# A change to a kernel

A Trainium2 kernel in raw Bass. Each change is traced through the code before it is run; then its result is given, and at the end why.

## The inputs

From the reference program:

~~~python
kernel_name = 'mk_hybrid_d4_jaxref_r8_c849c6'
~~~

The reference program's inputs, by name, type and shape:

~~~text
L0_attn_a_x: float32 [2, 1024, 128]
L0_attn_a_Wq: float32 [128, 128]
L0_attn_a_bq: float32 [128]
L0_attn_a_Wk: float32 [128, 128]
L0_attn_a_bk: float32 [128]
L0_attn_a_Wv: float32 [128, 128]
L0_attn_a_bv: float32 [128]
L0_attn_a_Wo: float32 [128, 128]
L0_attn_a_bo: float32 [128]
L0_attn_b_Wq: float32 [128, 128]
L0_attn_b_Wk: float32 [128, 32]
L0_attn_b_Wv: float32 [128, 32]
L0_attn_b_Wo: float32 [128, 128]
L0_ffn_w1: float32 [128, 512]
L0_ffn_b1: float32 [512]
L0_ffn_w2: float32 [512, 128]
L0_ffn_b2: float32 [128]
L1_attn_a_ln1_w: float32 [128]
L1_attn_a_ln1_b: float32 [128]
L1_attn_a_conv_w: float32 [128, 1, 4]
L1_attn_a_conv_b: float32 [128]
L1_attn_a_qk_w: float32 [128, 128]
L1_attn_a_v_w: float32 [128, 128]
L1_attn_a_g_w: float32 [128, 128]
L1_attn_a_g_b: float32 [128]
L1_attn_a_o_w: float32 [128, 128]
L1_attn_a_onorm_w: float32 [128]
L1_attn_a_onorm_b: float32 [128]
L1_attn_a_gamma_attn: float32 [16, 1, 1]
L1_attn_a_ln2_w: float32 [128]
L1_attn_a_ln2_b: float32 [128]
L1_attn_a_gate_w: float32 [512, 128]
L1_attn_a_up_w: float32 [512, 128]
L1_attn_a_down_w: float32 [128, 512]
L1_attn_a_gamma1: float32 [128]
L1_attn_a_gamma2: float32 [128]
L1_attn_b_Wq: float32 [128, 128]
L1_attn_b_bq: float32 [128]
L1_attn_b_Wk: float32 [128, 128]
L1_attn_b_bk: float32 [128]
L1_attn_b_Wv: float32 [128, 128]
L1_attn_b_bv: float32 [128]
L1_attn_b_Wo: float32 [128, 128]
L1_attn_b_bo: float32 [128]
L1_ffn_wqkv: float32 [2, 128, 1536]
L1_ffn_q_scale: float32 [2, 64]
L1_ffn_k_scale: float32 [2, 64]
L1_ffn_wo: float32 [2, 512, 128]
L1_ffn_ln_g: float32 [2, 128]
L1_ffn_ln_b: float32 [2, 128]
L1_ffn_w1: float32 [2, 128, 682]
L1_ffn_b1: float32 [2, 682]
L1_ffn_w2: float32 [2, 341, 128]
L1_ffn_b2: float32 [2, 128]
L2_attn_a_Wq: float32 [128, 128]
L2_attn_a_bq: float32 [128]
L2_attn_a_Wk: float32 [128, 128]
L2_attn_a_bk: float32 [128]
L2_attn_a_Wv: float32 [128, 128]
L2_attn_a_bv: float32 [128]
L2_attn_a_Wo: float32 [128, 128]
L2_attn_a_bo: float32 [128]
L2_attn_b_ln_g: float32 [128]
L2_attn_b_ln_b: float32 [128]
L2_attn_b_sq_w: float32 [128, 128]
L2_attn_b_sq_b: float32 [128]
L2_attn_b_srw_w: float32 [128, 128]
L2_attn_b_srw_b: float32 [128]
L2_attn_b_res_scale: float32 [1]
L2_attn_b_in_proj_w: float32 [128, 512]
L2_attn_b_conv_w: float32 [256, 4]
L2_attn_b_conv_b: float32 [256]
L2_attn_b_x_proj_w: float32 [256, 40]
L2_attn_b_dt_w: float32 [8, 256]
L2_attn_b_dt_b: float32 [256]
L2_attn_b_A_log: float32 [256, 16]
L2_attn_b_D: float32 [256]
L2_attn_b_out_proj_w: float32 [256, 128]
L2_ffn_W_fc: float32 [512, 128]
L2_ffn_ln_w: float32 [512]
L2_ffn_ln_b: float32 [512]
L2_ffn_W_proj: float32 [128, 512]
L3_attn_a_Wq: float32 [8, 128, 128]
L3_attn_a_bq: float32 [8, 128]
L3_attn_a_Wk: float32 [8, 128, 128]
L3_attn_a_bk: float32 [8, 128]
L3_attn_a_Wv: float32 [8, 128, 128]
L3_attn_a_bv: float32 [8, 128]
L3_attn_a_Wo: float32 [8, 128, 128]
L3_attn_a_bo: float32 [8, 128]
L3_attn_a_g1: float32 [8, 128]
L3_attn_a_be1: float32 [8, 128]
L3_attn_a_g2: float32 [8, 128]
L3_attn_a_be2: float32 [8, 128]
L3_attn_a_W1: float32 [8, 128, 512]
L3_attn_a_c1: float32 [8, 512]
L3_attn_a_W2: float32 [8, 512, 128]
L3_attn_a_c2: float32 [8, 128]
L3_attn_a_gf: float32 [128]
L3_attn_a_bef: float32 [128]
L3_attn_b_theta_log: float32 [64]
L3_attn_b_nu_log: float32 [64]
L3_attn_b_gamma_log: float32 [64]
L3_attn_b_B_re: float32 [64, 128]
L3_attn_b_B_im: float32 [64, 128]
L3_attn_b_C_re: float32 [128, 64]
L3_attn_b_C_im: float32 [128, 64]
L3_attn_b_D: float32 [128]
L3_ffn_ln1_scale: float32 [128]
L3_ffn_ln1_shift: float32 [128]
L3_ffn_wq: float32 [128, 128]
L3_ffn_wk: float32 [128, 128]
L3_ffn_wv: float32 [128, 128]
L3_ffn_wo: float32 [128, 128]
L3_ffn_bo: float32 [128]
L3_ffn_ln2_scale: float32 [128]
L3_ffn_ln2_shift: float32 [128]
L3_ffn_gate_w: float32 [128, 8]
L3_ffn_w1: float32 [8, 128, 256]
L3_ffn_w2: float32 [8, 128, 256]
L3_ffn_w3: float32 [8, 256, 128]
~~~

## The kernel

This version passes the check below. Parts that the changes do not touch are left out, as marked.

~~~python
import numpy as np
import concourse.bass as bass
from concourse import mybir
from contextlib import ExitStack
F32 = mybir.dt.float32
BF16 = mybir.dt.bfloat16
I32 = mybir.dt.int32
ACT = mybir.ActivationFunctionType
ALU = mybir.AluOpType
AX = mybir.AxisListType
PLAN = ["L0a", "L0f", "L0b", "L0f", "L1a", "L1f0", "L1f1", "L1b", "L1f0", "L1f1", "L2a", "L2f", "L2m", "L2f",
        "L3a0", "L3a1", "L3a2", "L3a3", "L3a4", "L3a5", "L3a6", "L3a7", "L3f", "L3l", "L3f"]
# ... lines 13 to 17 left out
TERMS = [(0, 0), (0, 1), (1, 0), (1, 1), (0, 2), (2, 0)]
# ... lines 19 to 35 left out
def half_arrays():
# ... lines 37 to 41 left out
    pad = np.zeros((128, 4096), np.float32)
    pad[0:3] = 1
    return [("I", np.eye(128)), ("LOWQ", np.where(k <= i, 0, NEG)), ("LOWK", np.where(i <= k, 0, NEG)),
            ("BAND", np.where(band, 0, NEG)), ("BAND0", np.where(band & (own | (i >= 64)), 0, NEG)), ("EXP8", three(np.kron(np.eye(16), np.ones((1, 8))))),
            ("EXP64", three(np.kron(np.eye(8), np.ones((1, 64))))), ("J8", three(np.eye(8))), ("J32", three(np.eye(32)))], pad
# ... lines 47 to 129 left out
            o = np.zeros((384, 128), a.dtype)
            o[:HID] = a
            return kt(o)
        out = [("q", 512, lambda: w()[:, :512]), ("k", 512, lambda: w()[:, 512:1024]),
               ("v", 512, lambda: w()[:, 1024:]), ("wo", 512, lambda: kt(i[p + "wo"][l])),
               ("w1", 768, w1), ("w2", 384, w2), ("b1", 6, b1), ("b2", 1, lambda: col(i[p + "b2"][l])),
               ("lg", 1, lambda: col(i[p + "ln_g"][l])), ("lb", 1, lambda: col(i[p + "ln_b"][l])),
               ("sq", 1, lambda: two(i[p + "q_scale"][l])), ("sqs", 1, lambda: two(i[p + "q_scale"][l][s64])),
               ("sk", 1, lambda: two(i[p + "k_scale"][l])), ("sks", 1, lambda: two(i[p + "k_scale"][l][s64]))]
        return out + [(n, 1024, (lambda t=t: t)) for n, t in zip(("tqc", "tqs", "tkc", "tks"), xpos_tables())]
    if sec in ("L1b", "L2a"):
        p = {"L1b": "L1_attn_b_", "L2a": "L2_attn_a_"}[sec]
        o = {"L1b": HEADS, "L2a": np.arange(128)}[sec]
        return [("wq", 128, lambda: i[p + "Wq"].T[:, o]), ("wk", 128, lambda: i[p + "Wk"].T[:, o]), ("wv", 128, lambda: i[p + "Wv"].T),
                ("wo", 128, lambda: i[p + "Wo"].T), ("bv", 128, lambda: rows(i[p + "bv"][None, :])),
                ("bq", 1, lambda: col(i[p + "bq"][o])), ("bk", 1, lambda: col(i[p + "bk"][o])), ("bo", 1, lambda: col(i[p + "bo"]))]
    if sec == "L2f":
        p = "L2_ffn_"
        return [("wf", 512, lambda: i[p + "W_fc"].T), ("wp", 512, lambda: kt(i[p + "W_proj"].T)),
                ("w", 4, lambda: col(i[p + "ln_w"])), ("b", 4, lambda: col(i[p + "ln_b"]))]
    if sec == "L2m":
        p = "L2_attn_b_"
        out = [("sq_w", 128, lambda: i[p + "sq_w"]), ("srw_w", 128, lambda: i[p + "srw_w"]), ("in", 512, lambda: i[p + "in_proj_w"]),
               ("xp", 80, lambda: kt(i[p + "x_proj_w"])), ("dtw", 256, lambda: rows(i[p + "dt_w"])),
               ("out", 256, lambda: kt(i[p + "out_proj_w"])), ("cw", 8, lambda: kt(i[p + "conv_w"])),
               ("al", 32, lambda: kt(i[p + "A_log"])), ("rs", 1, lambda: np.broadcast_to(i[p + "res_scale"][None, :], (128, 1)))]
        for n, c in (("ln_g", 1), ("ln_b", 1), ("sq_b", 1), ("srw_b", 1), ("conv_b", 2), ("dt_b", 2), ("D", 2)):
            out.append((n, c, lambda n=n: col(i[p + n])))
        return out
    if sec.startswith("L3a"):
        p, l = "L3_attn_a_", int(sec[-1])
        out = lin_attn(p, i, l) + [("w1", 512, lambda: i[p + "W1"][l]), ("w2", 512, lambda: kt(i[p + "W2"][l])),
                                   ("c1", 4, lambda: col(i[p + "c1"][l]))]
        for n in ("g1", "be1", "g2", "be2", "c2"):
            out.append((n, 1, lambda n=n: col(i[p + n][l])))
        return out + [(n, 1, lambda n=n: col(i[p + n])) for n in ("gf", "bef")]
    if sec == "L3f":
        p = "L3_ffn_"
        out = [(n, 128, lambda n=n: i[p + n][:, HEADS]) for n in ("wq", "wk")]
        out += [(n, 128, lambda n=n: i[p + n]) for n in ("wv", "wo")]
        out += [("gate", 8, lambda: i[p + "gate_w"]), ("w1", 2048, lambda: i[p + "w1"].transpose(1, 0, 2).reshape(128, 2048)),
                ("w2", 2048, lambda: i[p + "w2"].transpose(1, 0, 2).reshape(128, 2048)),
                ("w3", 2048, lambda: i[p + "w3"].reshape(16, 128, 128).transpose(1, 0, 2).reshape(128, 2048))]
        return out + [(n, 1, lambda n=n: col(i[p + n])) for n in ("bo", "ln1_scale", "ln1_shift", "ln2_scale", "ln2_shift")]
    if sec == "L3l":
        p = "L3_attn_b_"
        two = lambda n: np.concatenate([i[p + n], i[p + n]])[:, None]
        return [("b", 128, lambda: np.concatenate([i[p + "B_re"].T, i[p + "B_im"].T], 1)),
                ("bs", 128, lambda: np.concatenate([i[p + "B_im"].T, i[p + "B_re"].T], 1)),
                ("ca", 128, lambda: np.concatenate([i[p + "C_re"].T, i[p + "C_im"].T], 0)),
                ("cb", 128, lambda: np.concatenate([i[p + "C_im"].T, i[p + "C_re"].T], 0)),
                ("th", 1, lambda: two("theta_log")), ("nu", 1, lambda: two("nu_log")), ("ga", 1, lambda: two("gamma_log")),
                ("D", 1, lambda: col(i[p + "D"]))]
    raise KeyError(sec)
def places(plan):
    at, where = 0, {}
    for sec in ["CST"] + plan:
        if sec in where:
            continue
        begin, names = at, {}
        for n, c, _ in layout(sec, None):
            names[n] = (at - begin, c)
            at += c
        where[sec] = (begin, at - begin, names)
    return where, at
class Flag:
    def __init__(self, flags, name):
        self.flags, self.name, self.line, self.at = flags, name, None, {}
    def up(self, key=None, by=1):
        self.line = self.flags.line_of(self.name)
        self.line[1] += by
        self.at[key] = self.newest()
        return (self.line[0], by)
    def also(self, key):
        self.at[key] = self.newest()
    def on(self, key):
        return (None, 0) if COUNTING[0] else self.at[key]
# ... lines 207 to 213 stand in the diff
    def __getattr__(self, name):
        if name not in self.all:
            self.all[name] = Flag(self, name)
        return self.all[name]
    def line_of(self, name):
        called = name if name in LINES else name.split("_")[0] + "_" + self.engine
        if called not in self.lines:
            self.lines[called] = [self.ctx.enter_context(self.nc.semaphore(called)), 0]
        return self.lines[called]
    def restart(self):
        for line in self.lines.values():
            line[1] = 0
class Counter:
    def __getattr__(self, name):
        return self.same
    def same(self, *a, **k):
        return self
class Waits:
    def __init__(self, e):
        self.e, self.seen = e, {}
    def wait_ge(self, sem, value):
        if self.seen.get(id(sem), 0) < value:
            self.seen[id(sem)] = value
            self.e.wait_ge(sem, value)
def deal(places, items):
    return {item: places[n % len(places)] for n, item in enumerate(items)}
def drain(steps):
    for _ in steps:
        pass
def attention_units(causal):
    return [(k, qc, kti, nk) for k in range(8) for qc in range(2) for nk in [4 * qc + 4 if causal else 8] for kti in range(nk)]
def attention_order(causal):
    units = attention_units(causal)
    pairs = [(k, i, rr, k0) for k in range(8) for i in range(8) for rr in range(2)
             for k0 in range(0, 128 * (i + 1) if causal else 1024, 512)]
    wide = lambda p: (min(512, 128 * (p[1] + 1) - p[3]) if causal else 512) + 90
    halves = 2 * len(units)
    rate = sum(wide(p) for p in pairs) / halves
    begin = {}
    for n, (k, qc, kti, nk) in enumerate(units):
        begin.setdefault((k, qc), 2 * n)
    lead, total = 0, 0
    for p in pairs:
        total += wide(p)
        lead = max(lead, total - rate * (begin[p[0], p[1] // 4] - 7))
    out, waiting, taken = [], [], [0]
    def put(kind, banks, *args):
        out.append((kind, taken[0]) + args)
        taken[0] += banks
    def settle(now):
        for item in sorted([x for x in waiting if x[0] <= now], key=lambda x: x[0]):
            waiting.remove(item)
            put(*item[1:])
    issued, n = 0, 0
    def maxima(until, now):
        nonlocal issued, n
        while n < len(pairs) and issued + wide(pairs[n]) / 2 <= until:
            k, i, rr, k0 = pairs[n]
            put("max", 2, *pairs[n])
            issued += wide(pairs[n])
            n += 1
            if i % 2 and rr and (n == len(pairs) or pairs[n][0:3] != (k, i, rr)):
                waiting.append((now + 4, "rows", 1, k, i))
            if now < 0:
                now += 1
                settle(now)
    maxima(lead, -1000)
    rest = [x[0] for x in waiting]
    for z, x in enumerate(list(waiting)):
        waiting[z] = (x[0] - max(rest) + 4,) + x[1:]
    for h in range(halves):
        u, p2 = divmod(h, 2)
        maxima(lead + rate * (h + 1), h)
        put("front", 0, u, p2)
        if p2 and u:
            put("back", 0, u - 1)
# ... lines 290 to 305 left out
def program(nc, plan, wall, half, pad, xin, out):
    where, _ = places(plan)
    ctx = ExitStack()
    with ctx:
# ... lines 310 to 315 left out
        AR = sb("AR", 12 * 2048 + 1024)
# ... lines 317 to 324 left out
        F = Flags(nc, ctx)
        x_done = [F.x0, F.x1, F.x2, F.x3]
        w_in = [F.w_in0, F.w_in1]
        swap_in = [F.swap_in0, F.swap_in1, F.swap_in2, F.swap_in3]
        qk_in = [F.qk_in0, F.qk_in1, F.qk_in2]
# ... lines 330 to 348 left out
        def x_ready(s, c):
            if s < 0:
                return F.x_in.on("x")
            if plan[s] == "L1f0":
                return F.geglu_x.on((s, c))
            return x_done[c].on(s)
        def mm(e, o, *pairs):
            for n, (l, r) in enumerate(pairs):
# ... lines 357 to 450 left out
        def head_pe(e, w, s):
            drain(ln_pe(e, w, s, X, lambda c: [x_ready(s - 1, c)], ALL, LA, LB))
# ... lines 453 to 458 left out
        def parts3(e, w, parts, f, rest):
            e.tensor_copy(parts[0], f).then_inc(*F.dve_step.up())
            w.wait_ge(*F.dve_step.newest())
            e.tensor_tensor(rest, f, parts[0], ALU.subtract).then_inc(*F.dve_step.up())
            w.wait_ge(*F.dve_step.newest())
            e.tensor_copy(parts[1], rest).then_inc(*F.dve_step.up())
            w.wait_ge(*F.dve_step.newest())
            return e.tensor_tensor(parts[2], rest, parts[1], ALU.subtract)
# ... lines 467 to 587 left out
        def la_act(e, w, k, W, chunks, banks, own):
            pairs, bs, at = la_places(k, chunks, banks)
            f, x, qe, qr, num, rows = la_slots(chunks, own)
            for n, i in enumerate(pairs):
# ... lines 592 to 700 left out
        def mlp_act(e, w, k, b1, chunks, banks, own):
            at, h = mlp_places(chunks, banks), mlp_slots(chunks, own)
            for n, c in enumerate(list(chunks) + [None]):
# ... lines 704 to 725 left out
                if m != 1:
                    yield
            yield
            w.wait_ge(*free[banks[0]])
            w.wait_ge(*F.mlp_gelu.on((k, c, 3)))
            mm(e, bank(banks[0]), *[(w2[:, ts_(m)], slot_of(own[m])) for m in range(4)]).then_inc(*F.mlp_down.up((k, c)))
            free[banks[0]] = added(c)
            yield
        def narrow_act(e, w, k, b1, c, banks, own):
            for m in range(4):
                w.wait_ge(*F.mlp_up.on((k, c, m)))
                e.activation(slot_of(own[m]), bank(banks[m % 2]), ACT.Gelu, bias=b1[:, m:m + 1]).then_inc(*F.mlp_gelu.up((k, c, m)))
                if m != 1:
                    yield
            yield
            yield
        def narrow_dve(e, w, k, c, banks, add):
            for _ in range(4):
                yield
            w.wait_ge(*F.mlp_down.on((k, c)))
            add(e, w, c, bank(banks[0]))
            yield
        def add_x(s, b):
            def add(e, w, c, p):
                if b is None:
                    e.tensor_tensor(X[:, cs(c)], p, X[:, cs(c)], ALU.add).then_inc(*x_done[c].up(s))
                else:
                    stt(e, X[:, cs(c)], p, b, X[:, cs(c)], ALU.add, ALU.add).then_inc(*x_done[c].up(s))
            return add
        def x_added(s):
            return lambda c: x_done[c].on(s)
        def normal(k):
            return lambda c: F.ln_out.on((k, c))
        def l0a_pe(e, w, s, W):
            drain(la_pe(e, w, s, big(0), normal(s), W, ALL, LATE, OWN8, s, x_added(s)))
        def l0a_act(e, w, s, W):
            drain(la_act(e, w, s, W, ALL, LATE, OWN8))
        def l0a_dve(e, w, s, W):
            drain(la_dve(e, w, s, W, ALL, LATE, OWN8, add_x(s, W("bo"))))
        def l0a_pool(e, w, s, W):
            w.wait_ge(*x_ready(s - 1, 3))
            e.memset(LAV[:, :, 128:129], 1.0).then_inc(*F.la_ones.up(s))
        def l0f_pe(e, w, s, W):
            drain(mlp_pe(e, w, s, big(0), normal(s), W("w1"), W("w2"), ALL, LATE, OWN8, x_added(s)))
        def l0f_act(e, w, s, W):
            drain(mlp_act(e, w, s, W("b1"), ALL, LATE, OWN8))
        def l0f_dve(e, w, s, W):
            drain(mlp_dve(e, w, s, ALL, LATE, add_x(s, W("b2"))))
        def l0f_pool(e, w, s, W):
            pass
        QP = [AR[:, 2048 + 1024 * i:3072 + 1024 * i].bitcast(BF16) for i in range(3)]
        KP = [AR[:, 5120 + 1024 * i:6144 + 1024 * i].bitcast(BF16) for i in range(3)]
        Q5 = [AR[:, 12288 + 1024 * z:13312 + 1024 * z].bitcast(BF16).rearrange("p (r t) -> p r t", r=2) for z in range(3)]
        K5 = [AR[:, 15360 + 1024 * z:16384 + 1024 * z].bitcast(BF16).rearrange("p (r t) -> p r t", r=2) for z in range(3)]
        VA = AR[:, 8192:8192 + 16 * 168]
        ATTT = AR[:, 18432:20480]
        ATT = AR[:, 23552:25600].rearrange("p (t n) -> p t n", n=128)
        PR = [AR[:, 20480 + 1024 * r:21504 + 1024 * r] for r in range(3)] + [AR[:, 11264:12288]]
        MB = [MBT[:, 512 * r:512 * r + 512].rearrange("p (n g m) -> p n g m", n=4, g=2) for r in range(2)]
        MF = [SM[:, 64 + 64 * r:96 + 64 * r] for r in range(3)]
        def ring(k):
            return k % 3
        def split_act(e, w, k, n, parts, c, f, bias):
            e.activation(parts[0][:, cs(c)], f, ACT.Identity, bias=bias).then_inc(*F.split_high.up((k, n)))
        def split_dve(e, w, k, n, parts, c, f, bias):
            rest = slot(5 + n % 3)
            if n >= 3:
                w.wait_ge(*F.split_low.on((k, n - 3)))
            w.wait_ge(*F.split_high.on((k, n)))
            stt(e, rest, f, bias, parts[0][:, cs(c)], ALU.add, ALU.subtract).then_inc(*F.split_rest.up((k, n)))
            w.wait_ge(*F.split_rest.on((k, n)))
            e.tensor_copy(parts[1][:, cs(c)], rest).then_inc(*F.split_middle.up((k, n)))
        def split_pool(e, w, k, n, parts, c):
            w.wait_ge(*F.split_middle.on((k, n)))
            e.tensor_tensor(parts[2][:, cs(c)], slot(5 + n % 3), parts[1][:, cs(c)], ALU.subtract).then_inc(*F.split_low.up((k, n)))
        def pads_sp(e, w, s):
            for c in ALL:
                w.wait_ge(*x_ready(s - 1, c))
            for z in range(3):
                for g in range(2):
                    e.dma_start(Q5[z][64 * g:64 * g + 3, :, :], pad[3:6, 0:2048]).then_inc(*qk_in[z].up(("pad", s, g, 0), 16))
                    e.dma_start(K5[z][64 * g:64 * g + 3, :, :], pad[0:3, 0:2048]).then_inc(*qk_in[z].up(("pad", s, g, 1), 16))
        def fetch_sp(e, w, s, k):
            z, b, a = k % 3, k // 4, k % 4
            if k >= 3:
                w.wait_ge(*F.at_score.on((s, "end", k - 3)))
# ... lines 812 to 822 stand in the diff
                if kind == "max":
                    k, i, rr, k0 = args
                    z, wide = k % 3, (128 * (i + 1) if causal else 1024)
# ... lines 826 to 831 stand in the diff
                        w.wait_ge(*free[p])
                        t = e.matmul(bank(p, m), l, r, start=True, stop=not diag)
                        if not diag:
                            t.then_inc(*F.at_scores_max.up((s, k, i, rr, k0, g)))
                    if diag:
                        for g in range(2):
                            e.matmul(bank(ring(n + g))[:, m - 128:m], H["I"], H["LOWQ"], start=False, stop=True).then_inc(
                                *F.at_scores_max.up((s, k, i, rr, k0, g)))
                    for g in range(2):
                        free[ring(n + g)] = F.at_max.on((s, k, i, rr, k0, g))
                if kind == "rows":
                    k, i = args
                    p = bank(ring(n))
                    w.wait_ge(*F.at_max_parts.on((s, k, i)))
                    w.wait_ge(*free[ring(n)])
                    for q2 in range(2):
                        for r2 in range(2):
                            l = MBT[:, 512 * ((i // 2) % 2) + 256 * q2 + 128 * r2:512 * ((i // 2) % 2) + 256 * q2 + 128 * r2 + 67]
                            t = mm(e, p[0:67, 256 * r2 + 128 * q2:256 * r2 + 128 * q2 + 128], (l, H["I"]))
                    t.then_inc(*F.at_max_turned.up((s, k, i)))
                    free[ring(n)] = F.at_max_rows.on((s, k, i))
                if kind == "front":
                    u, p2 = args
                    k, qc, kti, nk = units[u]
                    z, ks = k % 3, 3 + 2 * p2
                    off = max(0, 128 * kti - 512 * qc) if causal else 0
                    sv = PS[:, 512 * ks:512 * ks + 1024].rearrange("p (j t) -> p j t", j=2)
                    w.wait_ge(*free[ks])
                    w.wait_ge(*free[ks + 1])
                    w.wait_ge(*F.at_max_rows.on((s, k, 4 * qc + 3)))
                    diag = causal and 128 * kti >= 512 * qc
                    for g in range(2):
                        l, r = K5[z][64 * g:64 * g + 51, p2, ts_(kti)], Q5[z][64 * g:64 * g + 51, p2, 512 * qc + off:512 * qc + 512]
                        t = e.matmul(sv[:, g, off:512], l, r, start=True, stop=not diag)
                    if diag:
                        for g in range(2):
                            t = e.matmul(sv[:, g, off:off + 128], H["I"], H["LOWK"], start=False, stop=True)
                    t.then_inc(*F.at_score.up((s, u, p2)))
                    if kti == nk - 1 and p2 == 1 and qc == 1:
                        F.at_score.also((s, "end", k))
                    free[ks] = free[ks + 1] = F.at_exp.on((s, u, p2))
                if kind == "back":
                    u = args[0]
                    k, qc, kti, nk = units[u]
                    b, a = divmod(k, 4)
                    off = max(0, 128 * kti - 512 * qc) if causal else 0
                    if u == 0 or u == len(units) // 2:
                        w.wait_ge(*F.v_dve.on((s, 8 * b + 7)))
                        w.wait_ge(*F.v_act.on((s, 8 * b + 6)))
                    w.wait_ge(*F.at_exp.on((s, u, 1)))
                    w.wait_ge(*free[7])
                    for j in range(4):
                        pv = PR[(2 * u + j // 2) % 4].rearrange("p (j t) -> p j t", j=2)
                        v0 = vhead(4 * a + j)
                        t = e.matmul(bank(7)[32 * j:32 * j + 32, off:512], V[:, 8 * b + kti, v0:v0 + 32], pv[:, j % 2, off:512],
                                     start=(kti == 0), stop=(kti == nk - 1))
                    t.then_inc(*F.at_pv.up((s, u)))
                    if kti == nk - 1:
                        free[7] = F.at_sums.on((s, k, qc))
                if kind == "finish":
                    k, qc = args
                    p = ring(n)
                    w.wait_ge(*F.at_sums.on((s, k, qc)))
                    w.wait_ge(*free[p])
                    for i in range(4):
                        t = e.transpose(bank(p)[:, ts_(i)], slot(qc)[:, ts_(i)], C("I"))
                    t.then_inc(*F.at_sums_turned.up((s, k, qc)))
                    free[p] = F.at_divided.on((s, k, qc))
                if kind == "turn":
                    c, p = args[0], ring(n)
                    w.wait_ge(*F.at_divided.on((s, 4 * (c // 2) + 3, c % 2)))
                    w.wait_ge(*free[p])
                    for i in range(4):
                        t = e.transpose(bank(p)[:, ts_(i)], ATT[:, 4 * c + i, :], C("I"))
                    t.then_inc(*F.at_turned.up((s, c)))
                    free[p] = F.at_out.on((s, c))
                if kind == "out":
# ... lines 909 to 913 left out
        def attention_act(e, w, s, scale, causal):
            units = units_of[causal]
            for kind, n, *args in order[causal]:
                if kind == "rows":
# ... lines 918 to 920 left out
                    copy(e, Q5[k % 3][0:3, :, pos], p[0:3, :].rearrange("p (r t) -> p r t", r=2))
                    copy(e, Q5[k % 3][64:67, :, pos], p[64:67, :].rearrange("p (r t) -> p r t", r=2)).then_inc(*F.at_max_rows.up((s, k, i)))
# ... lines 923 to 933 left out
                if kind == "back":
                    u = args[0]
                    k, qc, kti, nk = units[u]
                    if kti == nk - 1:
                        w.wait_ge(*F.at_pv.on((s, u)))
                        copy(e, slot(qc), bank(7)).then_inc(*F.at_sums.up((s, k, qc)))
                if kind == "turn":
                    c = args[0]
                    w.wait_ge(*F.at_turned.on((s, c)))
                    copy(e, ATTT[:, cs(c)], bank(ring(n))).then_inc(*F.at_out.up((s, c)))
        pairs_of_max = [(k, i) for k in range(8) for i in range(1, 8, 2)]
        def attention_dve(e, w, s, causal, add):
            for kind, n, *args in order[causal]:
                if kind == "max":
                    k, i, rr, k0 = args
                    wide, pair = (128 * (i + 1) if causal else 1024), 4 * k + i // 2
                    m, mf = min(512, wide - k0), MF[pair % 3]
                    mh = mf[:, 0:16].rearrange("p (n h) -> p n h", h=2)
                    if pair >= 3 and i % 2 == 0 and rr == 0 and k0 == 0:
                        w.wait_ge(*F.at_max_parts.on((s,) + pairs_of_max[pair - 3]))
                    for g in range(2):
                        at = 4 * (i % 2) + 2 * rr + g
                        w.wait_ge(*F.at_scores_max.on((s, k, i, rr, k0, g)))
                        e.tensor_reduce(mh[:, at, k0 // 512:k0 // 512 + 1], bank(ring(n + g), m), AX.X, ALU.max,
                                        negate=True).then_inc(*F.at_max.up((s, k, i, rr, k0, g)))
                    if i % 2 and rr and k0 + m == wide and wide > 512:
                        w.wait_ge(*F.at_max.newest())
                        e.tensor_tensor(mf[:, 16:24], mh[:, :, 0], mh[:, :, 1], ALU.min).then_inc(*F.at_max_all.up((s, k, i)))
                if kind == "finish":
                    k, qc = args
                    b, a = divmod(k, 4)
                    v = bank(ring(n)).rearrange("p (i j n) -> p i j n", i=4, j=4)
                    rv = SV[:, 64 + 64 * qc:80 + 64 * qc].rearrange("p (i j) -> p i j", i=4)
                    tile = 8 * b + 4 * qc
                    o = ATT[:, tile:tile + 4, 32 * a:32 * a + 32].rearrange("p i (j n) -> p i j n", j=4)
                    w.wait_ge(*F.at_sums_turned.on((s, k, qc)))
                    e.reciprocal(rv, v[:, :, :, 8]).then_inc(*F.dve_step.up())
                    w.wait_ge(*F.dve_step.newest())
                    e.tensor_tensor(o, v[:, :, :, 0:8], rv.unsqueeze(3).to_broadcast([128, 4, 4, 8]), ALU.mult).then_inc(*F.at_divided.up((s, k, qc)))
                if kind == "out":
                    c = args[0]
                    w.wait_ge(*F.at_projected.on((s, c)))
                    add(e, w, c, bank(ring(n)))
        def attention_pool(e, w, s, causal):
            for pair, (k, i) in enumerate(pairs_of_max):
                mb, mf = MB[pair % 2], MF[pair % 3]
                wide = 128 * (i + 1) if causal else 1024
                m8 = mf[:, 16:24] if wide > 512 else mf[:, 0:16].rearrange("p (n h) -> p n h", h=2)[:, :, 0]
                m8, r8 = m8.rearrange("p (n g) -> p n g", g=2), mf[:, 24:32].rearrange("p (n g) -> p n g", g=2)
                if pair >= 2:
                    w.wait_ge(*F.at_max_turned.on((s,) + pairs_of_max[pair - 2]))
                if wide > 512:
                    w.wait_ge(*F.at_max_all.on((s, k, i)))
                else:
                    w.wait_ge(*F.at_max.on((s, k, i, 1, 0, 1)))
                e.tensor_copy(mb[:, :, :, 0], m8).then_inc(*F.pool_step.up())
                w.wait_ge(*F.pool_step.newest())
                e.tensor_tensor(r8, m8, mb[:, :, :, 0], ALU.subtract).then_inc(*F.pool_step.up())
                w.wait_ge(*F.pool_step.newest())
                e.tensor_copy(mb[:, :, :, 1], r8).then_inc(*F.pool_step.up())
                w.wait_ge(*F.pool_step.newest())
                e.tensor_tensor(mb[:, :, :, 2], r8, mb[:, :, :, 1], ALU.subtract).then_inc(*F.at_max_parts.up((s, k, i)))
        def project_v_pe(e, w, s, n, ready, W, bname, heads, banks):
            for i in range(16):
                b = banks[i % len(banks)]
                w.wait_ge(*ready(i // 4))
                w.wait_ge(*free[b])
                more = [(C("ONE")[0:1, :], W(bname)[0:1, :])] if bname else []
                mm(e, bank(b, 8 * heads), (n[:, ts_(i)], W("wv")), *more).then_inc(*F.v_mm.up((s, i)))
                free[b] = F.v_dve.on((s, i)) if i % 2 else F.v_act.on((s, i))
        def project_v_act(e, w, s, V, heads, banks):
            w.wait_ge(*F.v_ones.on(s))
            for i in range(0, 16, 2):
                dst = V[:, i, 0:9 * heads].rearrange("p (h d) -> p h d", d=9)[:, :, 0:8]
                w.wait_ge(*F.v_mm.on((s, i)))
                copy(e, dst, bank(banks[i % len(banks)], 8 * heads).rearrange("p (h d) -> p h d", d=8)).then_inc(*F.v_act.up((s, i)))
# ... lines 1010 to 1015 stand in the diff
            for c in ALL:
                w.wait_ge(*ready(c))
                w.wait_ge(*free[banks[c]])
                mm(e, bank(banks[c]), (wo, src[:, cs(c)])).then_inc(*F.out_mm.up((k, c)))
                free[banks[c]] = added(c)
        def out_dve(e, w, k, banks, add):
            for c in ALL:
                w.wait_ge(*F.out_mm.on((k, c)))
                add(e, w, c, bank(banks[c]))
        V4 = VA[:, 0:16 * 59].rearrange("p (t n) -> p t n", n=59)
        V16 = VA.rearrange("p (t n) -> p t n", n=168)
        ROPE = [("wq", "wqs", "cq", "sq", QP), ("wk", "wks", "ck", "sk", KP)]
        def l0b_pe(e, w, s, W):
            n = big(0)
            for j in range(8):
                c, side = divmod(j, 2)
                k = 2 * j % 8
                w.wait_ge(*F.ln_out.on((s, c)))
                w.wait_ge(*free[k])
                mm(e, bank(k), (W(ROPE[side][0]), n[:, cs(c)])).then_inc(*F.rope_mm.up((s, j)))
                free[k] = F.rope_cos.on((s, j))
                w.wait_ge(*free[k + 1])
                mm(e, bank(k + 1), (W(ROPE[side][1]), n[:, cs(c)])).then_inc(*F.rope_mm_turned.up((s, j)))
                free[k + 1] = F.rope_sin.on((s, j))
            project_v_pe(e, w, s, n, normal(s), W, None, 4, OWN8)
            attention_pe(e, w, s, V4, lambda h: 9 * (h // 4), False, W("wo"), x_added(s))
        def l0b_act(e, w, s, W):
            for j in range(8):
# ... lines 1044 to 1049 stand in the diff
            w.wait_ge(*x_ready(s - 1, 3))
            e.memset(V4, 1.0).then_inc(*F.v_ones.up(s))
            for j in range(9):
                if j < 8:
                    c, side = divmod(j, 2)
                    _, _, tc, tsn, _ = ROPE[side]
                    pos, f, r = cs(c % 2), slot(j % 3), slot(3 + j % 2)
                    w.wait_ge(*F.rope_mm.on((s, j)))
                    e.tensor_tensor(f, bank(2 * j % 8), W(tc)[:, pos], ALU.mult).then_inc(*F.rope_cos.up((s, j)))
                    w.wait_ge(*F.rope_mm_turned.on((s, j)))
                    e.tensor_tensor(r, bank(2 * j % 8 + 1), W(tsn)[:, pos], ALU.mult).then_inc(*F.rope_sin.up((s, j)))
                    w.wait_ge(*F.rope_sin.on((s, j)))
                    e.tensor_tensor(f, f, r, ALU.add).then_inc(*F.rope_sum.up((s, j)))
                if j >= 1:
                    c, side = divmod(j - 1, 2)
                    split_dve(e, w, s, j - 1, ROPE[side][4], c, slot((j - 1) % 3), 0.0)
            project_v_dve(e, w, s, V4, 4, OWN8)
            attention_dve(e, w, s, False, add_x(s, None))
        def l0b_pool(e, w, s, W):
            for j in range(8):
                c, side = divmod(j, 2)
                split_pool(e, w, s, j, ROPE[side][4], c)
            attention_pool(e, w, s, False)
        SIDES = [("wq", "bq", QP), ("wk", "bk", KP)]
        def attn16_pe(e, w, s, W, n, ready, causal, bv, added):
            for j in range(8):
                c, side = divmod(j, 2)
                w.wait_ge(*ready(c))
                w.wait_ge(*free[j])
                mm(e, bank(j), (W(SIDES[side][0]), n[:, cs(c)])).then_inc(*F.qk_mm.up((s, j)))
                free[j] = F.split_rest.on((s, j))
            project_v_pe(e, w, s, n, ready, W, bv, 16, OWN8)
            attention_pe(e, w, s, V16, lambda h: 9 * h, causal, W("wo"), added)
        def attn16_act(e, w, s, W, causal, biased):
            for j in range(8):
# ... lines 1085 to 1101 stand in the diff
            attention_pool(e, w, s, causal)
        def l1b_pe(e, w, s, W):
            attn16_pe(e, w, s, W, big(0), normal(s), False, "bv", x_added(s))
        def l1b_act(e, w, s, W):
            attn16_act(e, w, s, W, False, True)
        def l1b_dve(e, w, s, W):
            attn16_dve(e, w, s, W, False, True, add_x(s, W("bo")))
        def l1b_pool(e, w, s, W):
            attn16_pool(e, w, s, False)
        HP = AR[:, 2048:2048 + 2 * 1027].rearrange("p (b t) -> p b t", b=2)
        KPAD = AR[:, 4 * 2048:4 * 2048 + 2 * 1025].rearrange("p (b t) -> p b t", b=2)
        def glu_places(m_all, banks):
            items = []
            for c in range(5):
                if c < 4:
                    items += [(name, c, m) for m in range(m_all) for name in ("gate", "up")]
                if c >= 1:
                    items += [("down", c - 1)]
            return deal(banks, items), deal(OWN8, [(c, m) for c in ALL for m in range(m_all)])
        def glu_pe(e, w, k, n, ready, gate, up, down, m_all, banks, added):
            at, h = glu_places(m_all, banks)
            for c in range(5):
                if c < 4:
                    w.wait_ge(*ready(c))
                    for m in range(m_all):
                        b = at["gate", c, m]
                        w.wait_ge(*free[b])
                        mm(e, bank(b), (gate[:, ts_(m)], n[:, cs(c)])).then_inc(*F.glu_gate.up((k, c, m)))
                        free[b] = F.glu_bent.on((k, c, m))
                        b = at["up", c, m]
                        w.wait_ge(*free[b])
                        mm(e, bank(b), (up[:, ts_(m)], n[:, cs(c)])).then_inc(*F.glu_up.up((k, c, m)))
                        free[b] = F.glu_h.on((k, c, m))
                if c >= 1:
                    b = at["down", c - 1]
                    w.wait_ge(*free[b])
                    w.wait_ge(*F.glu_h.on((k, c - 1, m_all - 1)))
                    mm(e, bank(b), *[(down[:, ts_(m)], slot(h[c - 1, m])) for m in range(m_all)]).then_inc(*F.glu_down.up((k, c - 1)))
                    free[b] = added(c - 1)
                yield
        def glu_act(e, w, k, f, bias, m_all, banks):
            at, h = glu_places(m_all, banks)
            for c in ALL:
                for m in range(m_all):
                    before = c * m_all + m - 8
                    if before >= 0:
                        w.wait_ge(*F.glu_down.on((k, before // m_all)))
                    w.wait_ge(*F.glu_gate.on((k, c, m)))
                    if bias is None:
                        e.activation(slot(h[c, m]), bank(at["gate", c, m]), f).then_inc(*F.glu_bent.up((k, c, m)))
                    else:
                        e.activation(slot(h[c, m]), bank(at["gate", c, m]), f, bias=bias[:, m:m + 1]).then_inc(*F.glu_bent.up((k, c, m)))
                yield
        def glu_dve(e, w, k, bias, m_all, banks, add):
            at, h = glu_places(m_all, banks)
            for c in range(5):
                if c < 4:
                    for m in range(m_all):
                        hh, p = slot(h[c, m]), bank(at["up", c, m])
                        w.wait_ge(*F.glu_up.on((k, c, m)))
                        w.wait_ge(*F.glu_bent.on((k, c, m)))
                        if bias is None:
                            e.tensor_tensor(hh, hh, p, ALU.mult).then_inc(*F.glu_h.up((k, c, m)))
                        else:
                            stt(e, hh, p, bias[:, m:m + 1], hh, ALU.add, ALU.mult).then_inc(*F.glu_h.up((k, c, m)))
                if c >= 1:
                    w.wait_ge(*F.glu_down.on((k, c - 1)))
                    add(e, w, c - 1, bank(at["down", c - 1]))
                yield
        def l1a_pe(e, w, s, W):
            n, xc, v, h, x1 = big(0), big(3), big(6), big(11), big(10)
            drain(ln_pe(e, w, (s, 1), n, lambda c: [F.ln_out.on((s, c))], ALL, LA, LB))
            for c in ALL:
                w.wait_ge(*F.conv_out.on((s, c // 2)))
                w.wait_ge(*free[c])
                mm(e, bank(c), (W("qk"), xc[:, cs(c)])).then_inc(*F.conv_qk.up((s, c)))
                free[c] = F.conv_k.on((s, c))
# ... lines 1179 to 1237 left out
        def l1a_dve(e, w, s, W):
            n, xc, v, g = big(0), big(3), big(6), big(7)
            dec, rdec, s1, x1, h = big(8)[:, 0:1024], big(8)[:, 1024:2048], big(9), big(10), big(11)
            w.wait_ge(*x_ready(s - 1, 3))
# ... lines 1242 to 1301 left out
        def l1a_pool(e, w, s, W):
            v, g, dec, s1, x1 = big(6), big(7), big(8)[:, 0:1024], big(9), big(10)
            w.wait_ge(*x_ready(s - 1, 3))
# ... lines 1305 to 1341 left out
        def l1f_dense(slot_):
# ... lines 1343 to 1346 left out
            if g < 8:
                for j, at in enumerate((0, 1, 2, 3, 5, 6, 9, 10)):
                    if n == at:
                        first += [("a", g, j)]
                second = [("norm", g, j) for j, at in enumerate((2, 3, 4, 4, 6, 7, 10, 11)) if n == at] + second
# ... lines 1352 to 1357 left out
                second += [("v", g, j) for j, at in enumerate((8, 11, 14, 15) if g else (8, 11, 12, 12)) if n == at]
# ... lines 1359 to 1706 left out
        def l2a_pe(e, w, s, W):
            n, q, kk = big(0), big(1), big(2)
            for side, wn in enumerate(("wq", "wk")):
                for c in ALL:
                    k = 4 * (1 - side) + c
                    w.wait_ge(*F.ln_out.on((s, c)))
                    w.wait_ge(*free[k])
                    mm(e, bank(k), (W(wn), n[:, cs(c)])).then_inc(*F.one_qk.up((s, side, c)))
                    free[k] = F.one_qk_copied.on((s, side, c))
# ... lines 1716 to 1751 left out
        def l2a_act(e, w, s, W):
            n, q, kk = big(0), big(1), big(2)
            for side, (bn, dst) in enumerate((("bq", q), ("bk", kk))):
                for c in ALL:
                    w.wait_ge(*F.one_qk.on((s, side, c)))
                    e.activation(dst[:, cs(c)], bank(4 * (1 - side) + c), ACT.Identity, bias=W(bn)).then_inc(*F.one_qk_copied.up((s, side, c)))
# ... lines 1758 to 1780 left out
        def l2a_dve(e, w, s, W):
            sc = float(np.float32(128.0) ** np.float32(-0.5))
            for u, (b, i) in enumerate(ROWS):
# ... lines 1784 to 1875 left out
        def l2f_dve(e, w, s, W):
            at = l2f_banks()
            for z, name in enumerate(("wf", "wp")):
# ... lines 1879 to 1941 left out
        def l2m_pe(e, w, s, W):
# ... lines 1943 to 1949 left out
            for n_, (c, d) in enumerate(IN):
# ... lines 1951 to 2017 left out
        def l2m_act(e, w, s, W):
# ... lines 2019 to 2021 left out
            for n_, (c, d) in enumerate(IN):
# ... lines 2023 to 2079 left out
        def l2m_dve(e, w, s, W):
# ... lines 2081 to 2119 left out
            for k, (b, d, j) in enumerate(STEPS):
# ... lines 2121 to 2142 left out
        def l2m_pool(e, w, s, W):
            w.wait_ge(*x_ready(s - 1, 3))
# ... lines 2145 to 2152 left out
            for k, (b, d, j) in enumerate(STEPS):
# ... lines 2154 to 2178 left out
        def layers_pe(e, w, s0, c):
            chunks, banks, own, A, B, sq = stream(c)
            h, r1, h1, r2 = big(0), big(6), big(7), big(8)
            yield from ln_pe(e, w, (s0, "in"), X, lambda c: [x_ready(s0 - 1, c)], chunks, A, B, sq)
# ... lines 2183 to 2230 left out
        def l3a_pool(e, w, s0):
            w.wait_ge(*x_ready(s0 - 1, 3))
# ... lines 2233 to 2370 left out
        def l3f_pool(e, w, s, W):
# ... lines 2372 to 2374 left out
            for u, (c, x) in enumerate(MOE):
# ... lines 2376 to 2483 left out
        def preamble(w):
            w.wait_ge(*F.consts_in.on("half"))
            w.wait_ge(*F.x_in.on("x"))
        def sp_main(e):
            w, F.engine = Waits(e), "sp"
            b0, nb, _ = where["CST"]
            e.dma_start(CS[:, :], wall[:, b0:b0 + nb]).then_inc(*F.consts_in.up("full", 16))
            e.dma_start(H16[:, :], half[:, :]).then_inc(*F.consts_in.up("half", 16))
            e.dma_start(X[:, :], xin[:, :]).then_inc(*F.x_in.up("x", 16))
            load(e, 0)
            for s, sec in enumerate(plan):
# ... lines 2495 to 2498 left out
                if s + 1 < len(plan) and sec != "L1f1":
                    for c in ALL:
                        w.wait_ge(*x_ready(s - 1, c))
# ... lines 2502 to 2511 left out
            e.dma_start(out[:, :], X[:, :]).then_inc(*F.out_done.up("out", 16))
            w.wait_ge(*F.out_done.on("out"))
        def pe_main(e):
            w, F.engine = Waits(e), "pe"
            for k in range(8):
                free[k] = F.x_in.on("x")
# ... lines 2518 to 2520 left out
            for s, sec in enumerate(plan):
# ... lines 2522 to 2527 left out
        def act_main(e):
# ... lines 2529 to 2532 left out
            for s, sec in enumerate(plan):
# ... lines 2534 to 2539 left out
        def dve_main(e):
# ... lines 2541 to 2544 left out
            for s, sec in enumerate(plan):
# ... lines 2546 to 2551 left out
        def pool_main(e):
# ... lines 2553 to 2557 left out
            for s, sec in enumerate(plan):
# ... lines 2559 to 2585 left out
def kernel(**inputs):
# ... lines 2587 to 2596 left out
    consts, pad = half_arrays()
    half = np.concatenate([a for _, a in consts], 1).astype(ml_dtypes.bfloat16)
    pad = pad[0:6].astype(ml_dtypes.bfloat16)
# ... lines 2600 to 2603 left out
    ap = nc.dram_tensor("pad", pad.shape, BF16, kind="ExternalInput").ap()
    ax = nc.dram_tensor("x_in", x.shape, F32, kind="ExternalInput").ap()
    ao = nc.dram_tensor("x_out", x.shape, F32, kind="ExternalOutput").ap()
    program(nc, PLAN, aw, ah, ap, ax, ao)
    r = _run(nc, [{"wall": wall, "half": half, "pad": pad, "x_in": x}], core_ids=[0])
    return r.results[0]["x_out"].reshape(128, 2, 1024).transpose(1, 2, 0)
~~~

## The check

Each version is built for the chip and then run in the instruction-level simulator with its race detector on. The run must end, and the outputs must be finite and agree with the reference within bounds. A version can fail by a data race, a semaphore race, a deadlock, NaN or inf, wrong values, a read of memory that it has not written, or a refusal by the build. The simulator fills memory that was never written with NaN and refuses most reads of bytes that still belong to an earlier tile.

## Change 1, to the kernel above

~~~diff
--- before.py
+++ after.py
@@ -207,7 +207,7 @@
     def newest(self):
         return (self.line[0], self.line[1])
 COUNTING = [True]
-LINES = ("w_in0", "w_in1", "swap_in0", "swap_in1", "swap_in2", "swap_in3", "qk_in0", "qk_in1", "qk_in2", "x_in", "consts_in", "out_done")
+LINES = ("w_in0", "w_in1", "swap_in0", "swap_in1", "swap_in2", "swap_in3", "qk_in0", "qk_in1", "qk_in2", "qk_first", "x_in", "consts_in", "out_done")
 class Flags:
     def __init__(self, nc, ctx):
         self.nc, self.ctx, self.all, self.lines, self.engine = nc, ctx, {}, {}, None
@@ -812,11 +812,19 @@
                 for g in range(2):
                     e.dma_start(Q5[z][64 * g:64 * g + 3, :, :], pad[3:6, 0:2048]).then_inc(*qk_in[z].up(("pad", s, k, g), 16))
             w.wait_ge(*F.split_low.on((s, 4 * b + 3)))
-            for side, T5, parts in ((0, Q5[z], QP), (1, K5[z], KP)):
-                for g in range(2):
-                    for n, term in enumerate(TERMS):
-                        e.dma_start(T5[64 * g + 3 + 8 * n:64 * g + 11 + 8 * n, :, :],
-                                    parts[term[side]][64 * g + 16 * a:64 * g + 16 * a + 16, 1024 * b:1024 * b + 1024]).then_inc(*qk_in[z].up((s, k), 16))
+            for side in (0, 1) if k else (0,):
+                fetch_side(e, s, k, side, lambda: qk_in[z].up((s, k), 16))
+        def fetch_side(e, s, k, side, landed):
+            z, b, a = k % 3, k // 4, k % 4
+            T5, parts = ((Q5[z], QP), (K5[z], KP))[side]
+            for g in range(2):
+                for n, term in enumerate(TERMS):
+                    e.dma_start(T5[64 * g + 3 + 8 * n:64 * g + 11 + 8 * n, :, :],
+                                parts[term[side]][64 * g + 16 * a:64 * g + 16 * a + 16, 1024 * b:1024 * b + 1024]).then_inc(*landed())
+        def fetch_act(e, w, s):
+            w.wait_ge(*qk_in[0].on(("pad", s, 1, 1)))
+            w.wait_ge(*F.split_low.on((s, 3)))
+            fetch_side(e, s, 0, 1, lambda: F.qk_first.up(s, 16))
         def attention_pe(e, w, s, V, vhead, causal, wo, added):
             units = units_of[causal]
             for kind, n, *args in order[causal]:
@@ -826,6 +834,7 @@
                     m = min(512, wide - k0)
                     diag = causal and k0 + m == wide
                     w.wait_ge(*qk_in[z].on((s, k)))
+                    w.wait_ge(*F.qk_first.on(s))
                     for g in range(2):
                         p = ring(n + g)
                         l, r = Q5[z][64 * g:64 * g + 51, rr, ts_(i)], K5[z][64 * g:64 * g + 51, rr, k0:k0 + m]
@@ -1010,6 +1019,7 @@
         def project_v_dve(e, w, s, V, heads, banks):
             for i in range(1, 16, 2):
                 dst = V[:, i, 0:9 * heads].rearrange("p (h d) -> p h d", d=9)[:, :, 0:8]
+                w.wait_ge(*F.v_ones.on(s))
                 w.wait_ge(*F.v_mm.on((s, i)))
                 e.tensor_copy(dst, bank(banks[i % len(banks)], 8 * heads).rearrange("p (h d) -> p h d", d=8)).then_inc(*F.v_dve.up((s, i)))
         def out_pe(e, w, k, src, ready, wo, banks, added):
@@ -1044,6 +1054,7 @@
                 c, side = divmod(j, 2)
                 w.wait_ge(*F.rope_sum.on((s, j)))
                 split_act(e, w, s, j, ROPE[side][4], c, slot(j % 3), 0.0)
+            fetch_act(e, w, s)
             project_v_act(e, w, s, V4, 4, OWN8)
             attention_act(e, w, s, float(np.float32(128.0) ** np.float32(-0.5)), False)
         def l0b_dve(e, w, s, W):
@@ -1085,17 +1096,18 @@
                 c, side = divmod(j, 2)
                 w.wait_ge(*F.qk_mm.on((s, j)))
                 split_act(e, w, s, j, SIDES[side][2], c, bank(j), W(SIDES[side][1]) if biased else 0.0)
+            fetch_act(e, w, s)
             project_v_act(e, w, s, V16, 16, OWN8)
             attention_act(e, w, s, float(8.0 ** -0.5), causal)
         def attn16_dve(e, w, s, W, causal, biased, add):
-            w.wait_ge(*x_ready(s - 1, 3))
-            e.memset(V16, 1.0).then_inc(*F.v_ones.up(s))
             for j in range(8):
                 c, side = divmod(j, 2)
                 split_dve(e, w, s, j, SIDES[side][2], c, bank(j), W(SIDES[side][1]) if biased else 0.0)
             project_v_dve(e, w, s, V16, 16, OWN8)
             attention_dve(e, w, s, causal, add)
         def attn16_pool(e, w, s, causal):
+            w.wait_ge(*x_ready(s - 1, 3))
+            e.memset(V16, 1.0).then_inc(*F.v_ones.up(s))
             for j in range(8):
                 c, side = divmod(j, 2)
                 split_pool(e, w, s, j, SIDES[side][2], c)
~~~

### Trace

1. The diff, hunk by hunk.
 - `LINES` gains `qk_first`, so a semaphore of that name can exist.
 - `fetch_sp` issues sides 0 and 1 for k>0 but only side 0 for k=0. `fetch_side` is the old double loop with a `landed` callback. `fetch_act` waits on `qk_in[0]` and `split_low`, then issues 12 DMAs into `K5[0]` that increment `qk_first`.
 - `attention_pe` adds a wait on `qk_first` to "max".
 - `project_v_dve` adds a wait on `v_ones`.
 - `l0b_act` and `attn16_act` call `fetch_act` between the splits and `project_v_act`.
 - The memset of `V16` and its `x_ready` wait move from `attn16_dve` to `attn16_pool`.

2. `qk_first` naming and counts. `line_of` returns the name itself for names in `LINES`, so this is its own semaphore, not a shared `qk_act` line. `fetch_side` makes 2 groups x 6 terms = 12 DMAs, each calling `landed()`, so the first attention section ends at 192 and the next adds another 192. `self.at[s]` keeps the last value. PE waits for that total, and the Activation engine issues no further `qk_first` DMA until the next attention section, which is ordered behind the end of this one through X. That wait is a full count with nothing extra in flight.

3. k=0 data coverage. `K5[0]` rows 64g+3 to 64g+50 come from the 12 Activation-queue DMAs (6 terms x 8 rows), and rows 64g to 64g+2 from the pads. PE reads 51 rows, 64g to 64g+50. Its waits are `qk_in[z].on((s, k))`, which for k=0 is now 4 pads + 12 fetches = 16 x 16 = 256 above the section's base, and `qk_first.on(s)`. Every row read has a writer and a wait. The old count was 64 + 24x16 = 448; `up` recomputes it, so no stale constant remains.

4. Sources of the fetch. `KP[...]` columns 0:1024 for b=0 are chunks 0 and 1, units j=1 and j=3. `split_low.on((s, 3))` comes from Pool after `split_middle`, which follows `split_rest`, which follows `split_high`. All three parts for j up to 3 are complete there, including Activation's own `parts[0]`. Closed by `w.wait_ge(*F.split_low.on((s, 3)))`.

5. What does the first wait of `fetch_act` rest on? `w.wait_ge(*qk_in[0].on(("pad", s, 1, 1)))`. For z=0, `pads_sp` issues four DMAs on `qk_in[0]`: (g0,Q), (g0,K), (g1,Q), (g1,K). Key `("pad", s, 1, 1)` is base+64. That is not the final count of the section's first phase: the k=0 fetch adds 12x16 to the same semaphore, up to base+256.

6. Can a k=0 fetch increment arrive before all four pads have finished? In `fetch_sp` with k=0, the `if k >= 3:` block is skipped, pad DMAs included. The only wait left is `split_low.on((s, 3))`. That comes from Pool, DVE, Activation and PE, none of which waits on the pads before it in the printed lines. So SP issues 12 side-0 DMAs on `qk_in[0]` with no wait for the four pad DMAs on that semaphore. The DMA page of the Trainium skill says that completion is not FIFO per issuing engine, and that two DMAs in flight on one semaphore can let early engine completions of the later one fill the count. Example: three pads done give 48, the fourth pad has posted 10 of 16, and a side-0 fetch supplies 6: the wait at 64 passes with a pad outstanding.

7. Does the timing keep them apart? Activation reaches `fetch_act` only after `split_high` for j=7. SP needs only `split_low` for j=3, so SP can have issued its side-0 fetch before or while Activation waits. Nothing holds those increments back until Activation has passed its wait. The later increments are thus concurrent with the wait at base+64. The caller in `sp_main` stands in left-out lines, so an unseen wait between pads and fetch cannot be excluded; none appears in either function.

8. How did the earlier code wait on `qk_in[0]`? PE waits for `(s, k)`, the total of everything issued so far. The next increments on z=0 belong to k=3, behind `at_score.on((s, "end", 0))`, which PE signals after its wait. No wait on an intermediate value is printed in that design, so the new one is of a different kind.

9. Would the early pass damage data? The pads write rows 64g to 64g+2, the fetch rows 64g+3 and up, so the bytes are disjoint. Either set of increments also follows SP's `x_ready` waits over all chunks, so old users of that AR range are finished. PE waits for the full 256 before reading. The values would therefore come out right; the fault is in the semaphore only.

10. `V16` memset on Pool. It writes AR columns 8192 to 10879, fp32 in SBUF, legal for that engine. It keeps `x_ready(s - 1, 3)`, the wait that left DVE. `v_ones.up` now lands on `v_pool`, since the engine suffix is Pool, and `Flag.up` stores the new line. Both writers of head columns wait: `project_v_act` already did, and `project_v_dve` by the added line. For `l0b` the memset stays on DVE and the added wait reads its own semaphore, already issued. Whether earlier DVE work on those columns runs past x chunk 3 stands in left-out lines.

11. Deadlock check. Activation waits on pads (SP, after `x_ready(s-1)`) and on `split_low` 3 (Pool, needing `split_high` up to 3, issued before). SP's first fetch needs no `qk_first`. PE's projection of V is issued before attention and its banks are released later by DVE and by Activation, which is only delayed. No cycle appears.

12. Weighing. Data order, coverage and the moved memset hold on the printed lines. One fault stands: Activation's wait for base+64 on `qk_in[0]` can be met by side-0 fetch increments instead of the pads, because SP issues those without waiting for the pads. It is met first in section `L0b`. The forecast is a report of a semaphore race, with some doubt over whether the detector treats DMAs of one issuing queue as ordered.

Verdict before the run: it fails with a semaphore race (chance of passing: 24 in 100).

### Result

The version failed with a semaphore race.

~~~text
SemaphoreRace: Activation (I-24991) waits for semaphore $104 qk_in0 >= 64, which can be met by SP (I-67) (incremented it to 16), SP (I-68) (incremented it to 32), SP (I-69) (incremented it to 48), SP (I-70) (incremented it to 64) and also by SP (I-89) (incremented it to 208), SP (I-90) (incremented it to 224), SP (I-91) (incremented it to 240), SP (I-92) (incremented it to 256): on hardware the wait may pass after either.
~~~

## Trying a fix

Step 6 found it: `fetch_act` waits for `qk_in0 >= 64`, meant for the pads (I-67 to I-70, 16 to 64), while the side-0 fetches, among them I-89 to I-92 (208 to 256), are unordered with it. The bytes are disjoint; Activation needs only `x_ready` over all chunks.

~~~diff
--- before.py
+++ after.py
@@ -823,5 +823,6 @@
                                 parts[term[side]][64 * g + 16 * a:64 * g + 16 * a + 16, 1024 * b:1024 * b + 1024]).then_inc(*landed())
         def fetch_act(e, w, s):
-            w.wait_ge(*qk_in[0].on(("pad", s, 1, 1)))
+            for c in ALL:
+                w.wait_ge(*x_ready(s - 1, c))
             w.wait_ge(*F.split_low.on((s, 3)))
             fetch_side(e, s, 0, 1, lambda: F.qk_first.up(s, 16))
~~~

No printed wait on a partial count of `qk_in[0]` remains. Activation now waits for the same `x_ready` flags as `pads_sp`; their next increments follow attention, hence these waits. PE still needs 256 on `qk_in0` and 192 on `qk_first`, so pads and fetches have landed before its reads. The remaining risk is the memset of `V16` on Pool: it waits for chunk 3 alone, and users of those columns in left-out lines could overlap it. Chance of passing: 79 in 100.

The patched version passed the check.

The pass confirms that the wait for the pads on `qk_in[0]` was the fault and that `x_ready` can replace it; the patched version was not run on a chip. The patch cures the fault and gives up no part of the change. The words "needs only `x_ready`" go too far: `w.wait_ge(*F.split_low.on((s, 3)))` stays and is needed for the sources. The forecast's worry about `V16` rested on left-out lines; no race was reported there.

## Why change 1 failed

The rule comes from the message, and the DMA page of the Trainium skill gives the reason: of two DMAs in flight on one semaphore, the later can fill a count meant for the earlier.

In the kernel before the change, PE waited only for the whole `(s, k)` total.

Data on a chip look unharmed (not run): pads and fetches write disjoint rows, both after SP's `x_ready` waits, and PE waits for all of them. The early pass itself can happen there.

The trace in hindsight. Steps 5 to 7 decided it, and they hold: the wait at base+64, and side-0 fetches issued on the same semaphore with no wait for the pads. Step 9 already held the key to the repair: the bytes are disjoint, so Activation needs the pads' `x_ready` waits and not the pads.

The result settles the doubt in step 12: for this wait, the checker does not take the increments of these SP DMAs on `qk_in0` as landing in order. It also settles the possibility in step 7 of an unseen wait in `sp_main`, since the message shows the fetches unordered with the wait. Naming `L0b` rests on the order of `PLAN`; the message gives no section, though a count of 64 with base zero makes it likely. Step 10 left earlier DVE use of the `V16` columns to left-out lines; the patched version keeps the memset on Pool and passed.

To carry over. When a change adds a wait on an intermediate count of a DMA semaphore, check that every increment it does not count is ordered after the wait, or after the increments that the wait counts; otherwise make the later DMAs wait for the counted ones, wait for the full total, give the earlier group its own semaphore, or wait directly for the event that the count stood for.
